# A change to a kernel

A Trainium2 kernel in Tile for eight cores. Each change is traced through the code before it is run; then its result is given, and at the end why.

## The inputs

From the reference program:

~~~python
kernel_name = 'mk_adaln_ffn_d2_seqx_r4_6e4a70'
~~~

The reference program's inputs, by name, type and shape, before any split over the cores:

~~~text
x: bfloat16 [64, 64, 256]
cond_512: bfloat16 [64, 128]
L0_cond_weight: bfloat16 [256, 256]
L0_cond_bias: bfloat16 [256]
L0_cond_affine_w: bfloat16 [256, 128]
L0_cond_affine_b: bfloat16 [256]
L0_ffn_w1: bfloat16 [1024, 256]
L0_ffn_conv_w: bfloat16 [1024, 1, 3]
L0_ffn_conv_b: bfloat16 [1024]
L0_ffn_w2: bfloat16 [256, 1024]
L1_cond_W_dec: bfloat16 [128, 7710]
L1_cond_b_dec: bfloat16 [7710]
L1_cond_V: bfloat16 [30, 256]
L1_ffn_W_fc: bfloat16 [1024, 256]
L1_ffn_ln_w: bfloat16 [1024]
L1_ffn_ln_b: bfloat16 [1024]
L1_ffn_W_proj: bfloat16 [256, 1024]
~~~

## The kernel

This version passes the check below.

~~~python
import contextlib
import numpy as np
import concourse.bass as bass
import concourse.tile as tile
from concourse import mybir
from concourse.kernels.custom_comms.operand import get_peer_info
from concourse.libnrt import ArmIdentity, PhysicalAddress
A = mybir.AluOpType
AF = mybir.ActivationFunctionType
DT = mybir.dt
BF, F32, F16, I16 = DT.bfloat16, DT.float32, DT.float16, DT.int16
PSUM = bass.MemoryType.PSUM
POOL, SP = mybir.EngineType.Pool, mybir.EngineType.SP
NARMS = 256
SCHEDULE = [
    (21, "ACT", -1, 0), (25, "PE", 0, 0), (2, "PE", 1, 0), (26, "ACT", -1, 0), (0, "PE", 2, 0), (4, "DVE", -1, 0),
    (11, "PE", 3, 0), (27, "POOL", -1, 0), (3, "ACT", -1, 0), (1, "DVE", -1, 0), (8, "PE", 4, 0), (12, "DVE", -1, 0),
    (40, "POOL", -1, 0), (111, "PE", 5, 0), (5, "PE", 6, 0), (78, "PE", 0, 0), (9, "ACT", -1, 0), (6, "DVE", -1, 0),
    (103, "PE", 2, 0), (13, "ACT", -1, 0), (86, "PE", 1, 0), (10, "DVE", -1, 0), (104, "ACT", -1, 0), (7, "DVE", -1, 0),
    (87, "DVE", -1, 0), (14, "PE", 6, 1), (79, "DVE", -1, 0), (88, "PE", 3, 0), (131, "POOL", -1, 0), (15, "ACT", -1, 0),
    (28, "PE", 4, 0), (22, "ACT", -1, 0), (80, "PE", 1, 0), (16, "DVE", -1, 0), (29, "DVE", -1, 0), (58, "PE", 2, 0),
    (24, "ACT", -1, 0), (105, "PE", 0, 0), (30, "DVE", -1, 0), (17, "POOL", -1, 0), (82, "PE", 6, 0), (31, "DVE", -1, 0),
    (90, "PE", 4, 0), (130, "POOL", -1, 0), (59, "ACT", -1, 0), (19, "ACT", -1, 0), (41, "DVE", -1, 0), (81, "PE", -1, 0),
    (83, "ACT", -1, 0), (89, "PE", -1, 0), (107, "PE", 2, 0), (91, "ACT", -1, 0), (42, "DVE", -1, 0), (106, "PE", -1, 0),
    (23, "ACT", -1, 0), (84, "DVE", -1, 0), (143, "PE", 6, 0), (129, "POOL", -1, 0), (43, "PE", 4, 0), (92, "DVE", -1, 0),
    (144, "ACT", -1, 0), (76, "PE", -1, 0), (85, "DVE", -1, 0), (53, "ACT", -1, 0), (32, "PE", 1, 0), (93, "DVE", -1, 0),
    (77, "PE", -1, 0), (54, "POOL", -1, 0), (33, "ACT", -1, 0), (94, "DVE", -1, 0), (34, "POOL", -1, 0), (75, "PE", -1, 0),
    (95, "DVE", -1, 0), (96, "DVE", -1, 0), (97, "DVE", -1, 0), (134, "PE", 3, 0), (112, "ACT", -1, 0), (99, "DVE", -1, 0),
    (137, "PE", 6, 0), (98, "DVE", -1, 0), (132, "POOL", -1, 0), (100, "DVE", -1, 0), (115, "PE", 4, 0), (135, "ACT", -1, 0),
    (101, "PE", 1, 0), (116, "DVE", -1, 0), (113, "PE", 5, 0), (138, "ACT", -1, 0), (102, "DVE", -1, 0), (114, "PE", -1, 0),
    (35, "PE", 3, 0), (133, "ACT", -1, 0), (108, "DVE", -1, 0), (136, "POOL", -1, 0), (150, "PE", 4, 0), (36, "DVE", -1, 0),
    (117, "DVE", -1, 0), (145, "PE", 1, 0), (37, "DVE", -1, 0), (109, "DVE", -1, 0), (128, "POOL", -1, 0), (156, "PE", 6, 0),
    (38, "DVE", -1, 0), (118, "DVE", -1, 0), (146, "ACT", -1, 0), (110, "DVE", -1, 0), (162, "PE", 2, 0), (151, "ACT", -1, 0),
    (39, "DVE", -1, 0), (139, "POOL", -1, 0), (119, "DVE", -1, 0), (44, "DVE", -1, 0), (147, "PE", 3, 0), (47, "ACT", -1, 0),
    (121, "DVE", -1, 0), (163, "DVE", -1, 0), (157, "ACT", -1, 0), (152, "PE", 5, 0), (140, "POOL", -1, 0), (120, "DVE", -1, 0),
    (45, "DVE", -1, 0), (148, "ACT", -1, 0), (122, "DVE", -1, 0), (124, "DVE", -1, 0), (46, "PE", 0, 0), (123, "DVE", -1, 0),
    (158, "PE", 1, 0), (153, "ACT", -1, 0), (125, "DVE", -1, 0), (149, "DVE", -1, 0), (20, "DVE", -1, 0), (55, "DVE", -1, 0),
    (126, "PE", 4, 0), (48, "DVE", -1, 0), (159, "ACT", -1, 0), (56, "POOL", -1, 0), (164, "PE", 2, 0), (154, "DVE", -1, 0),
    (127, "DVE", -1, 0), (155, "DVE", -1, 0), (168, "PE", 6, 0), (160, "DVE", -1, 0), (165, "ACT", -1, 0), (50, "DVE", -1, 0),
    (142, "SP", -1, 0), (185, "PE", 3, 0), (161, "DVE", -1, 0), (141, "SP", -1, 0), (51, "DVE", -1, 0), (169, "ACT", -1, 0),
    (173, "PE", 5, 0), (166, "DVE", -1, 0), (186, "ACT", -1, 0), (167, "DVE", -1, 0), (52, "PE", 0, 0), (170, "PE", 4, 0),
    (174, "ACT", -1, 0), (191, "DVE", -1, 0), (63, "DVE", -1, 0), (62, "DVE", -1, 0), (192, "PE", 1, 0), (187, "PE", 2, 0),
    (171, "ACT", -1, 0), (193, "DVE", -1, 0), (194, "DVE", -1, 0), (179, "PE", 6, 0), (196, "DVE", -1, 0), (195, "DVE", -1, 0),
    (198, "ACT", -1, 0), (172, "DVE", -1, 0), (188, "ACT", -1, 0), (197, "DVE", -1, 0), (64, "PE", 3, 0), (199, "PE", 5, 0),
    (180, "DVE", -1, 0), (175, "PE", 0, 0), (65, "ACT", -1, 0), (200, "ACT", -1, 0), (66, "POOL", -1, 0), (189, "DVE", -1, 0),
    (201, "POOL", -1, 0), (202, "DVE", -1, 0), (49, "PE", 1, 0), (181, "PE", 4, 0), (176, "ACT", -1, 0), (203, "DVE", -1, 0),
    (212, "DVE", -1, 0), (213, "POOL", -1, 0), (57, "ACT", -1, 0), (204, "DVE", -1, 0), (182, "ACT", -1, 0), (205, "DVE", -1, 0),
    (60, "PE", 2, 1), (177, "DVE", -1, 0), (214, "POOL", -1, 0), (206, "PE", 3, 0), (215, "DVE", -1, 0), (178, "DVE", -1, 0),
    (61, "ACT", -1, 0), (255, "ACT", -1, 0), (74, "POOL", -1, 0), (183, "DVE", -1, 0), (216, "DVE", -1, 0), (184, "DVE", -1, 0),
    (217, "PE", 6, 0), (207, "DVE", -1, 0), (190, "DVE", -1, 0), (67, "DVE", -1, 0), (223, "DVE", -1, 0), (208, "PE", 5, 0),
    (68, "DVE", -1, 0), (218, "DVE", -1, 0), (224, "PE", 0, 0), (209, "ACT", -1, 0), (69, "DVE", -1, 0), (225, "DVE", -1, 0),
    (219, "PE", 1, 0), (210, "PE", 4, 0), (71, "PE", 2, 0), (220, "ACT", -1, 0), (226, "DVE", -1, 0), (70, "PE", 3, 0),
    (227, "DVE", -1, 0), (211, "ACT", -1, 0), (228, "DVE", -1, 0), (230, "DVE", -1, 0), (221, "PE", 6, 0), (229, "DVE", -1, 0),
    (72, "DVE", -1, 0), (73, "ACT", -1, 0), (231, "PE", 5, 0), (257, "PE", 0, 0), (222, "DVE", -1, 0), (256, "POOL", -1, 0),
    (232, "ACT", -1, 0), (262, "PE", 1, 0), (258, "ACT", -1, 0), (281, "PE", 4, 0), (233, "DVE", -1, 0), (235, "POOL", -1, 0),
    (276, "PE", 2, 0), (263, "ACT", -1, 0), (234, "DVE", -1, 0), (261, "PE", 3, 0), (246, "POOL", -1, 0), (264, "ACT", -1, 0),
    (236, "DVE", -1, 0), (266, "PE", -1, 0), (237, "DVE", -1, 0), (244, "POOL", -1, 0), (277, "ACT", -1, 0), (245, "DVE", -1, 0),
    (238, "PE", 6, 0), (282, "ACT", -1, 0), (259, "DVE", -1, 0), (248, "DVE", -1, 0), (275, "POOL", -1, 0), (283, "ACT", -1, 0),
    (247, "DVE", -1, 0), (267, "DVE", -1, 0), (260, "PE", 5, 0), (265, "PE", -1, 0), (268, "DVE", -1, 0), (249, "PE", 0, 0),
    (278, "ACT", -1, 0), (271, "DVE", -1, 0), (269, "DVE", -1, 0), (239, "DVE", -1, 0), (270, "POOL", -1, 0), (279, "PE", 1, 0),
    (284, "PE", -1, 0), (240, "PE", 2, 0), (250, "DVE", -1, 0), (294, "POOL", -1, 0), (280, "PE", 4, 0), (241, "ACT", -1, 0),
    (272, "DVE", -1, 0), (251, "PE", 3, 0), (242, "PE", 5, 0), (285, "PE", -1, 0), (273, "POOL", -1, 0), (252, "DVE", -1, 0),
    (243, "DVE", -1, 0), (253, "PE", 6, 0), (295, "PE", 0, 0), (286, "ACT", -1, 0), (254, "DVE", -1, 0), (300, "PE", 2, 0),
    (287, "DVE", -1, 0), (296, "ACT", -1, 0), (18, "DVE", -1, 0), (314, "PE", 3, 0), (288, "DVE", -1, 0), (290, "DVE", -1, 0),
    (318, "PE", 5, 0), (289, "POOL", -1, 0), (301, "ACT", -1, 0), (299, "PE", 6, 0), (297, "DVE", -1, 0), (319, "ACT", -1, 0),
    (313, "POOL", -1, 0), (291, "DVE", -1, 0), (274, "SP", -1, 0), (304, "PE", -1, 0), (315, "ACT", -1, 0), (302, "DVE", -1, 0),
    (298, "PE", 1, 0), (292, "POOL", -1, 0), (305, "DVE", -1, 0), (303, "PE", -1, 0), (306, "DVE", -1, 0), (316, "PE", 0, 0),
    (309, "DVE", -1, 0), (320, "PE", -1, 0), (307, "DVE", -1, 0), (317, "PE", 4, 0), (322, "ACT", -1, 0), (323, "DVE", -1, 0),
    (308, "POOL", -1, 0), (321, "PE", -1, 0), (324, "DVE", -1, 0), (310, "DVE", -1, 0), (325, "POOL", -1, 0), (293, "SP", -1, 0),
    (326, "DVE", -1, 0), (311, "POOL", -1, 0), (327, "DVE", -1, 0), (328, "POOL", -1, 0), (312, "SP", -1, 0), (329, "SP", -1, 0),
]
class Plan:
    def __init__(self, start, known):
        self.ops, self.start, self.known = [], start, known
    def op(self, engs, r=(), w=(), ps=None, lat=None, bias=0):
        self.ops.append(dict(engs=engs, r=tuple(r), w=tuple(w), ps=ps, lat=lat))
    def order(self):
        return SCHEDULE
def input_shard_spec():
    b = ("core_a", "core_b", "hbm")
    return {
        "x": (b, None, None),
        "cond_512": (b, None),
        "L0_ffn_w1": (b, None),
        "L0_ffn_w2": (None, b),
        "L1_ffn_W_fc": (b, None),
        "L1_ffn_W_proj": (None, b),
        "L1_ffn_ln_w": (b,),
        "L1_ffn_ln_b": (b,),
    }
def _ranks():
    table = {}
    for k in range(NARMS):
        arm = ArmIdentity(k, n=NARMS)
        table[(arm.node_id_4, arm.logical)] = arm.pa
    return table
def kernel(tc: tile.TileContext, ins: dict, outs: list) -> None:
    nc = tc.nc
    out = outs[0]
    v, s, g, pe = nc.vector, nc.scalar, nc.gpsimd, nc.tensor
    ranks = _ranks()
    PE_, ACT, DVE = mybir.EngineType.PE, mybir.EngineType.Activation, mybir.EngineType.DVE
    with (
        tc.tile_pool(name="const", bufs=1) as cp,
        tc.tile_pool(name="spare", bufs=1, space=PSUM) as sp_,
        tc.manual_schedule(engines={PE_, ACT, DVE, POOL, SP}),
        contextlib.ExitStack() as es,
    ):
        pools = [es.enter_context(tc.tile_pool(name=f"ps{b}", bufs=1, space=PSUM)) for b in range(7)]
        def T(shape, dt, name):
            return cp.tile(shape, dt, name=name)
        def bank(b, shape, dt=F32):
            per = 512 if dt == F32 else 1024
            n = int(np.prod(shape[1:]))
            assert n <= per
            t = pools[b].tile([128, per], dt, name="ps")[0:shape[0], 0:n]
            if len(shape) == 3:
                t = t.rearrange("p (a b) -> p a b", b=shape[2])
            elif len(shape) == 4:
                t = t.rearrange("p (a b c) -> p a b c", b=shape[2], c=shape[3])
            return t
        aff = T([128, 2, 128], BF, "aff")
        cond = T([8, 128], BF, "cond")
        wt = T([128, 2, 256], BF, "wt")
        x = T([128, 4, 256], BF, "x")
        wsh = [T([128, 256], BF, f"wsh{i}") for i in range(4)]
        wds = T([128, 960], BF, "wds")
        wtail = T([128, 30], BF, "wtail")
        bds = T([64, 960], BF, "bds")
        Us = T([64, 960], BF, "Us")
        Uf = T([64, 960], F32, "Uf")
        landc = T([128, 8, 8], BF, "landc")
        udram = nc.dram_tensor("u_rows", [8, 8, 960], BF)
        V = T([30, 256], BF, "V")
        cw = T([128, 8, 3], BF, "cw")
        cb = T([128, 8], BF, "cb")
        lnw = T([128, 1], BF, "lnw")
        lnb = T([128, 1], BF, "lnb")
        affb = T([128, 2], BF, "affb")
        biasT = T([128, 2], BF, "biasT")
        bdec2 = T([30, 1], BF, "bdec2")
        landm = [T([1, 8, n], F32, f"landm{n}") for n in (1, 3)]
        land1 = T([128, 8, 256], BF, "land1")
        land2 = T([128, 8, 256], BF, "land2")
        land3 = T([128, 8, 386], BF, "land3")
        lands = T([128, 8, 4], F32, "lands")
        land = [T([128, 8, 256], BF, f"dst{t}") for t in range(4)]
        junk = T([128, 512], BF, "junk")
        epsd = T([128, 1], F32, "epsd")
        ident = T([128, 128], BF, "ident")
        identf = T([128, 128], F32, "identf")
        onesf = T([128, 128], F32, "onesf")
        onesb = T([128, 128], BF, "onesb")
        mhalf = T([128, 1], F32, "mhalf")
        lneps = T([128, 1], F32, "lneps")
        g2 = T([128, 3, 8, 128], BF, "g2")
        msq = T([128, 4], F32, "msq")
        Vp = T([128, 2, 128], BF, "Vp")
        U = T([128, 2, 8, 128], BF, "U")
        u256 = T([128, 8], F32, "u256")
        hpad = T([128, 8, 8, 66], BF, "hpad")
        diag = T([128, 8, 3, 128], BF, "diag")
        y = T([128, 4, 257], F32, "y")
        gt = T([128, 4, 8, 129], BF, "gt")
        pay = T([128, 386], BF, "pay")
        pw = T([128, 256], BF, "pw")
        csum = T([128, 4], F32, "csum")
        wide = T([128, 512], BF, "wide")
        nsync, nact, npool = nc.sync.dma_start, s.dma_start, g.dma_start
        nsync(wsh[0][:], ins["L0_ffn_w1"][:, :])
        nact(aff[:], ins["L0_cond_affine_w"][:, :].rearrange("(j p) w -> p j w", p=128))
        nsync(cond[:], ins["cond_512"][:, :])
        nact(wt[:], ins["L0_cond_weight"][:, :].rearrange("(j p) c -> p j c", p=128))
        nsync(affb[:], ins["L0_cond_affine_b"][:].rearrange("(j p) -> p j", p=128))
        nsync(x[:], ins["x"][:, :, :].rearrange("b s c -> (b s) c").rearrange("(t p) c -> p t c", p=128))
        nsync(wsh[1][:].rearrange("p (d h) -> p d h", d=2), ins["L0_ffn_w2"][:, :].rearrange("(d p) h -> p d h", p=128))
        nsync(wsh[2][:], ins["L1_ffn_W_fc"][:, :])
        nsync(wsh[3][:].rearrange("p (d h) -> p d h", d=2), ins["L1_ffn_W_proj"][:, :].rearrange("(d p) h -> p d h", p=128))
        nsync(V[:], ins["L1_cond_V"][:, :])
        nsync(lnw[:], ins["L1_ffn_ln_w"][:].rearrange("(p o) -> p o", o=1))
        nsync(lnb[:], ins["L1_ffn_ln_b"][:].rearrange("(p o) -> p o", o=1))
        nsync(cb[:], ins["L0_ffn_conv_b"][:].rearrange("(j p) -> p j", p=128))
        nsync(bdec2[:], ins["L1_cond_b_dec"][7680:7710].rearrange("(p o) -> p o", o=1))
        nsync(wtail[:], ins["L1_cond_W_dec"][:, 7680:7710])
        rank = nc.sync.partition_id()
        nsync(wds[:], ins["L1_cond_W_dec"][:, bass.ds(rank * 960, 960)])
        nsync(bds[:], ins["L1_cond_b_dec"][bass.ds(rank * 960, 960)].rearrange("(o c) -> o c", o=1).to_broadcast([64, 960]))
        v.memset(epsd[:], 1e-8)
        v.memset(wide[:], 0.0)
        s.activation(junk[0:1, 0:1], epsd[0:1, :], AF.Sqrt)
        g.memset(ident[:], 0.0)
        g.affine_select(out=ident[:], in_=ident[:], compare_op=A.not_equal, fill=1.0, base=0, pattern=[[-1, 128]], channel_multiplier=1)
        cc_ = es.enter_context(tc.collective(
            replica_groups=[list(range(8))],
            shared_outs=[l[:] for l in [*landm, landc, land1, land2, land3, lands, *land]] + [udram[:, :, :]], sems=13))
        npool(biasT[:], ins["L0_cond_bias"][:].rearrange("(j p) -> p j", p=128))
        npool(cw[:], ins["L0_ffn_conv_w"][:, :, :].rearrange("(j p) o k -> p j (o k)", p=128))
        v.memset(onesf[:], 1.0)
        v.memset(onesb[:], 1.0)
        v.memset(mhalf[:], -0.5)
        v.memset(hpad[:].rearrange("p j b s -> p (j b) s")[:, :, 0:66:65], 0.0)
        v.memset(Vp[:], 0.0)
        v.memset(u256[:], 0.0)
        v.memset(gt[:, :, :, 128:129], 1.0)
        v.memset(y[:, :, 256:257], 1e-5)
        v.memset(pay[:, 384:386], 1.0)
        v.memset(lneps[:], 1e-5)
        spare = sp_.tile([128, 512], F32, name="spare")
        def filler():
            pe.matmul(spare[:], lhsT=wide[:, 0:128], rhs=wide[:], start=True, stop=True)
        PS = {}
        plan = Plan(
            {"PE": 12320, "ACT": 11660, "DVE": 9800, "POOL": 12000, "SP": 16500},
            dict(w0=11550, cond=11850, aff=11950, wt=12850, affb=13000, x=13300, biasT=14100, w1=14400, w2=14600, w3=15400, cw=15100, V=15500,
                 lnw=15600, lnb=15700, cb=16200, bd2=16400, wtail=16600, wds=18600, bds=19000, idle0=17100, idle1=17100, idle2=17100, ident=9350))
        op = plan.op
        gain = float(1.0 / np.sqrt(128).astype(np.float32))
        def one(eng, dur, fn, **kw):
            op({eng: (dur, fn)}, **kw)
        affT = T([128, 2, 128], BF, "affT")
        condT = T([128, 8], BF, "condT")
        wT = T([128, 2, 256], BF, "wT")
        wsq = T([128, 2, 256], BF, "wsq")
        st = T([128, 2, 8], F32, "st")
        st2 = T([128, 2, 8], BF, "st2")
        affbf = T([128, 2], F32, "affbf")
        cbf = T([128, 8], F32, "cbf")
        absacc = T([128, 4], F32, "absacc")
        msend = T([128, 4], F32, "msend")
        ms = T([128, 4], F32, "ms")
        mr = T([128, 4], F32, "mr")
        junk2 = T([128, 256], BF, "junk2")
        lnf = T([128, 2], F32, "lnf")
        qi4 = T([128, 4, 256], I16, "qi4")
        q4 = T([128, 4, 256], BF, "q4")
        w1s = T([128, 256], BF, "w1s")
        w2s = T([128, 256], BF, "w2s")
        fs = T([128, 2, 128], BF, "fs")
        xmT = T([128, 2, 8, 64], BF, "xmT")
        dsq = T([128, 2, 8], F32, "dsq")
        dcoT = T([128, 4, 8], BF, "dcoT")
        Ds = T([128, 4, 256], F32, "Ds")
        xq = T([128, 4, 256], BF, "xq")
        xqT = T([128, 2, 4, 128], BF, "xqT")
        am = T([128, 4], F32, "am")
        sc = T([128, 4], F32, "sc")
        sd = T([128, 4], F32, "sd")
        qi = T([128, 4, 256], I16, "qi")
        def tr_many(dst, srcs, idn=None):
            for d, a in zip(dst, srcs):
                pe.transpose(d, a, ident[:] if idn is None else idn)
        one("PE", 116, lambda: pe.transpose(PS["pcond"], cond[:], ident[0:8, 0:8]), r=["cond", "ident"], ps=("pcond", [128, 8], BF))
        op({"DVE": (69, lambda: v.tensor_copy(condT[:], PS["pcond"])), "ACT": (60, lambda: s.copy(condT[:], PS["pcond"]))}, r=["pcond"], w=["condT"])
        def share(k, dst, src, n=16):
            cc_.remote_dma_broadcast_einops(dst[:], src, remote_sem=cc_.sems[k], repeat="R p f -> S p R f")
            cc_.wait_inc(cc_.sems[k], n, acquire=[dst[:]])
        one("PE", 220, lambda: [pe.transpose(PS["paff"][:, j, :], aff[:, j, :], ident[:]) for j in range(2)], r=["aff", "ident"], ps=("paff", [128, 2, 128], BF))
        op({"DVE": (198, lambda: v.tensor_copy(affT[:], PS["paff"])), "ACT": (264, lambda: s.copy(affT[:], PS["paff"]))}, r=["paff"], w=["affT"])
        op({"DVE": (70, lambda: v.tensor_copy(affbf[:], affb[:])), "ACT": (60, lambda: s.copy(affbf[:], affb[:]))}, r=["affb"], w=["affbf"])
        one("PE", 50, lambda: [pe.matmul(PS["pst"][:, j, :], lhsT=affT[:, j, :], rhs=condT[:], start=True, stop=True) for j in range(2)], r=["affT", "condT"], ps=("pst", [128, 2, 8], F32))
        def f_st():
            for j in range(2):
                v.tensor_scalar(st[:, j, :], PS["pst"][:, j, :], gain, affbf[:, j:j + 1], A.mult, A.add)
        one("DVE", 266, f_st, r=["pst", "affbf"], w=["st"])
        one("DVE", 85, lambda: v.tensor_tensor(st2[:], st[:], st[:], A.mult), r=["st"], w=["st2"])
        for cc in range(2):
            one("PE", 214, lambda cc=cc: [pe.transpose(PS[f"pwt{cc}"][:, oc * 128:(oc + 1) * 128], wt[:, oc, cc * 128:(cc + 1) * 128], ident[:]) for oc in range(2)],
                r=["wt", "ident"], ps=(f"pwt{cc}", [128, 256], BF))
            sq = lambda cc=cc: s.square(wsq[:, cc, :], PS[f"pwt{cc}"])
            cp_ = lambda cc=cc: v.tensor_copy(wT[:, cc, :], PS[f"pwt{cc}"])
            if cc == 0:
                one("ACT", 264, sq, r=["pwt0"], w=["wsq", "wsq0"])
                one("DVE", 198, cp_, r=["pwt0", "wsq0"], w=["wT"])
            else:
                one("DVE", 198, cp_, r=["pwt1"], w=["wT", "wT1"])
                one("ACT", 264, sq, r=["pwt1", "wT1"], w=["wsq"])
        def f_sumsq():
            for oc in range(2):
                for cc in range(2):
                    pe.matmul(PS["psq"][:, oc, :], lhsT=wsq[:, cc, oc * 128:(oc + 1) * 128], rhs=st2[:, cc, :], start=cc == 0, stop=cc == 1)
        one("PE", 108, f_sumsq, r=["wsq", "st2"], ps=("psq", [128, 2, 8], F32))
        one("ACT", 158, lambda: s.activation(dsq[:], PS["psq"], AF.Sqrt, bias=epsd[:]), r=["psq"], w=["dsq"])
        def f_dco():
            with nc.allow_low_precision(reason="bf16 matmul operand"):
                v.reciprocal(dcoT[:, 0:2, :], dsq[:])
        one("DVE", 169, f_dco, r=["dsq"], w=["dcoT"])
        fb = lambda e: e.tensor_tensor(dcoT[:, 2:4, :], dsq[:], biasT[:].unsqueeze(2).to_broadcast([128, 2, 8]), A.mult)
        op({"DVE": (85, lambda: fb(v)), "POOL": (130, lambda: fb(g))}, r=["dsq", "biasT"], w=["bcoT"])
        one("DVE", 135, lambda: v.tensor_copy(identf[:], ident[:]), r=["ident"], w=["identf"], bias=-3000)
        op({"DVE": (73, lambda: v.tensor_copy(cbf[:], cb[:])), "ACT": (60, lambda: s.copy(cbf[:], cb[:]))}, r=["cb"], w=["cbf"])
        def f_lnf(cp_):
            cp_(lnf[:, 0:1], lnw[:])
            cp_(lnf[:, 1:2], lnb[:])
        op({"DVE": (140, lambda: f_lnf(v.tensor_copy)), "ACT": (120, lambda: f_lnf(s.copy))}, r=["lnw", "lnb"], w=["lnf"])
        def f_abs(i):
            return lambda: s.activation(junk2[:], wsh[i][:], AF.Abs, accum_out=absacc[:, i:i + 1])
        for i in range(4):
            one("ACT", 400, f_abs(i), r=[f"w{i}"], w=[f"abs{min(i, 1)}"])
        for k in range(2):
            i0, n = ((0, 1), (1, 3))[k]
            one("PE", 420 if k == 0 else 217, lambda i0=i0, n=n, k=k: pe.matmul(PS[f"pms{k}"], lhsT=onesf[:], rhs=absacc[:, i0:i0 + n], start=True, stop=True), r=[f"abs{k}"], ps=(f"pms{k}", [128, n], F32))
            one("ACT", 53, lambda i0=i0, n=n, k=k: s.mul(msend[:, i0:i0 + n], PS[f"pms{k}"], 2.0 ** -18), r=[f"pms{k}"], w=[f"msend{k}"])
            one("POOL", 60, lambda i0=i0, n=n, k=k: share(k, landm[k], msend[0:1, i0:i0 + n]), r=[f"msend{k}"], w=[f"landm{k}"], lat=2000)
            one("PE", 220 if k == 0 else 265, lambda n=n, k=k: pe.matmul(PS[f"pmr{k}"], lhsT=onesf[0:1, :], rhs=landm[k][:].rearrange("p r n -> p (r n)"), start=True, stop=True),
                r=[f"landm{k}"], ps=(f"pmr{k}", [128, 8 * n], F32))
            w_ = ms[:, i0:i0 + n]
            one("DVE", 66 if k == 0 else 95, lambda w_=w_, n=n, k=k: v.tensor_reduce(w_, PS[f"pmr{k}"].rearrange("p (r n) -> p n r", n=n), mybir.AxisListType.X, A.add), r=[f"pmr{k}"], w=[f"msa{k}"])
            one("DVE", 66, lambda k=k: v.tensor_scalar(ms[:, k:k + 1], ms[:, k:k + 1], 1e-5, None, A.max), r=[f"msa{k}"], w=[f"ms{k}", f"msb{k}"])
            if k:
                one("DVE", 66, lambda: v.tensor_scalar(ms[:, 2:4], ms[:, 2:4], 1e-6, None, A.add), r=["msa1"], w=["msb1"])
            one("DVE", 80, lambda w_=w_, i0=i0, n=n: v.reciprocal(mr[:, i0:i0 + n], w_), r=[f"msb{k}"], w=[f"mr{k}"])
        one("POOL", 60, lambda: share(9, landc, condT[:]), r=["condT"], w=["landc"], lat=2500, bias=-2000)
        for i in range(4):
            op({"DVE": (263, lambda i=i: v.tensor_scalar(qi4[:, i, :], wsh[i][:], mr[:, i:i + 1], None, A.mult)),
                "ACT": (400, lambda i=i: s.activation(qi4[:, i, :], wsh[i][:], AF.Identity, scale=mr[:, i:i + 1]))}, r=[f"mr{min(i, 1)}", f"w{i}"], w=[f"qi4{i}"])
            one("DVE", 196, lambda i=i: v.tensor_scalar(q4[:, i, :], qi4[:, i, :], -1.0, 1.0, A.max, A.min), r=[f"qi4{i}"], w=[f"q{i}"])
            one("PE", 241 if i == 0 else 132, lambda i=i: [pe.transpose(PS[f"pq{i}"][:, d, :], q4[:, i, d * 128:(d + 1) * 128], ident[:]) for d in range(2)], r=[f"q{i}"], ps=(f"pq{i}", [128, 2, 128], BF))
        two = lambda fa, fd, da, dd, **kw: op({"ACT": (da, fa), "DVE": (dd, fd)}, **kw)
        flat = lambda i: PS[f"pq{i}"].rearrange("p d q -> p (d q)")
        two(lambda: s.copy(w1s[:], flat(0)), lambda: v.tensor_copy(w1s[:], flat(0)), 264, 198, r=["pq0"], w=["w1s"])
        one("POOL", 60, lambda: share(2, land1, w1s[:]), r=["w1s"], w=["land1"], lat=2600)
        two(lambda: s.copy(w2s[:], flat(1)), lambda: v.tensor_copy(w2s[:], flat(1)), 264, 198, r=["pq1"], w=["w2s"])
        one("POOL", 60, lambda: share(3, land2, w2s[:]), r=["w2s"], w=["land2"], lat=2600)
        fsf = fs[:].rearrange("p d q -> p (d q)")
        two(lambda: s.copy(fsf, flat(2)), lambda: v.tensor_copy(fsf, flat(2)), 264, 198, r=["pq2"], w=["fs"])
        one("PE", 80, lambda: [pe.transpose(PS["pV"][:, cc, :], V[:, cc * 128:(cc + 1) * 128], ident[0:30, 0:30]) for cc in range(2)], r=["V"], ps=("pV", [128, 2, 30], BF))
        op({"DVE": (96, lambda: v.tensor_copy(Vp[:, :, 0:30], PS["pV"])), "ACT": (105, lambda: s.copy(Vp[:, :, 0:30], PS["pV"]))}, r=["pV"], w=["Vp"])
        one("PE", 140, lambda: [pe.matmul(PS["pG"], lhsT=Vp[:, cc, :], rhs=fs[:, cc, :], start=cc == 0, stop=cc == 1) for cc in range(2)], r=["Vp", "fs"], ps=("pG", [128, 128], F32))
        two(lambda: s.copy(pay[:, 0:128], PS["pG"]), lambda: v.tensor_copy(pay[:, 0:128], PS["pG"]), 158, 198, r=["pG"], w=["pay"])
        op({"DVE": (258, lambda: v.tensor_scalar(pay[:, 128:384], flat(3), lnf[:, 0:1], None, A.mult)), "ACT": (358, lambda: s.activation(pay[:, 128:384], flat(3), AF.Identity, scale=lnf[:, 0:1]))}, r=["pq3", "lnf"], w=["pw", "pay"])
        op({"DVE": (258, lambda: v.tensor_scalar(pw[:], flat(3), lnf[:, 1:2], None, A.mult)), "ACT": (358, lambda: s.activation(pw[:], flat(3), AF.Identity, scale=lnf[:, 1:2]))}, r=["pq3", "lnf"], w=["pw"])
        one("PE", 90, lambda: [pe.matmul(PS["pcs"][:, c:c + 1], lhsT=(pay[:, 128:384] if c < 2 else pw)[:, c % 2 * 128:c % 2 * 128 + 128], rhs=onesb[:, 0:1], start=True, stop=True) for c in range(4)], r=["pw"], ps=("pcs", [128, 4], F32))
        op({"ACT": (53, lambda: s.copy(csum[:], PS["pcs"])), "DVE": (66, lambda: v.tensor_copy(csum[:], PS["pcs"]))}, r=["pcs"], w=["csum"])
        one("POOL", 60, lambda: share(12, lands, csum[:]), r=["csum"], w=["lands"], lat=2300)
        bc = T([128, 4], F32, "bc")
        bh = T([128, 2, 4], BF, "bh")
        one("DVE", 100, lambda: v.tensor_reduce(bc[:], lands[:].rearrange("p r n -> p n r"), mybir.AxisListType.X, A.add), r=["lands"], w=["bc"])
        one("DVE", 66, lambda: v.tensor_copy(bh[:, 0, :], bc[:]), r=["bc"], w=["bh", "bh0"])
        one("DVE", 66, lambda: v.tensor_tensor(bh[:, 1, :], bc[:], bh[:, 0, :], A.subtract), r=["bh0"], w=["bh"])
        C = T([128, 256], F32, "C")
        for k, name in enumerate("BC"):
            def f_bv(name=name, k=k):
                for c in range(2):
                    for q in range(2):
                        pe.matmul(PS["pv" + name][:, c * 128:(c + 1) * 128], lhsT=bh[:, q, 2 * k + c:2 * k + c + 1].to_broadcast([128, 128]), rhs=ident[:], start=q == 0, stop=q == 1)
            one("PE", 264, f_bv, r=["bh"], ps=("pv" + name, [128, 256], F32))
        B = T([128, 256], F32, "B")
        two(lambda: s.copy(B[:], PS["pvB"]), lambda: v.tensor_copy(B[:], PS["pvB"]), 264, 331, r=["pvB"], w=["B"])
        two(lambda: s.copy(C[:], PS["pvC"]), lambda: v.tensor_copy(C[:], PS["pvC"]), 264, 331, r=["pvC"], w=["C"])
        one("POOL", 60, lambda: share(4, land3, pay[:]), r=["pay"], w=["land3"], lat=3700)
        for i in range(3):
            one("PE", 427, filler, r=[f"idle{i}"], w=[f"warm{i}"])
        def per_batch(dst, t, c, start):
            for q in range(2):
                for oc in range(2):
                    pe.matmul(dst[q * 64:(q + 1) * 64, oc * 128:(oc + 1) * 128], lhsT=dcoT[:, c + oc, 2 * t + q:2 * t + q + 1].to_broadcast([128, 64]), rhs=ident[:], start=start, stop=start or oc == 1)
        for h in range(2):
            for t in (2 * h, 2 * h + 1):
                one("PE", 136 if t else 214, lambda t=t: [pe.transpose(PS[f"pxt{t}"][:, cc, :], x[:, t, cc * 128:(cc + 1) * 128], ident[:]) for cc in range(2)], r=["x", "ident"], ps=(f"pxt{t}", [128, 2, 128], BF))
                def f_xm(t=t):
                    for cc in range(2):
                        for q in range(2):
                            s.activation(xmT[:, cc, 2 * t + q, :], PS[f"pxt{t}"][:, cc, q * 64:(q + 1) * 64], AF.Identity, scale=st[:, cc, 2 * t + q:2 * t + q + 1])
                op({"DVE": (335, lambda t=t: v.tensor_tensor(
                    xmT[:, :, 2 * t:2 * t + 2, :], PS[f"pxt{t}"].rearrange("p c (b s) -> p c b s", s=64),
                    st[:, :, 2 * t:2 * t + 2].unsqueeze(3).to_broadcast([128, 2, 2, 64]), A.mult)), "ACT": (800, f_xm)}, r=[f"pxt{t}", "st"], w=[f"xmT{t}"])
                def f_xw(t=t):
                    for cc in range(2):
                        pe.matmul(PS[f"py{t}"], lhsT=xmT[:, cc, 2 * t:2 * t + 2, :].rearrange("p b s -> p (b s)"), rhs=wT[:, cc, :], start=cc == 0, stop=False)
                one("PE", 216, f_xw, r=[f"xmT{t}", "wT"], ps=(f"py{t}", [128, 256], F32))
                one("PE", 112 if t < 2 else 214, lambda t=t: per_batch(PS[f"py{t}"], t, 2, False), r=["bcoT", "ident"], w=[f"py{t}"])
                one("PE", 112 if t < 2 else 214, lambda t=t: per_batch(PS[f"pd{t}"], t, 0, True), r=["dcoT", "ident"], ps=(f"pd{t}", [128, 256], F32))
                op({"ACT": (264, lambda t=t: s.copy(Ds[:, t, :], PS[f"pd{t}"])), "DVE": (331, lambda t=t: v.tensor_copy(Ds[:, t, :], PS[f"pd{t}"]))}, r=[f"pd{t}"], w=[f"Ds{t}"])
                one("DVE", 335, lambda t=t: v.tensor_tensor(y[:, t, 0:256], PS[f"py{t}"], Ds[:, t, :], A.mult), r=[f"py{t}", f"Ds{t}"], w=[f"y{t}"])
                one("DVE", 336, lambda t=t: v.tensor_reduce(am[:, t:t + 1], y[:, t, :], mybir.AxisListType.X, A.max, apply_absolute_value=True), r=[f"y{t}"], w=[f"am{h}"])
            one("DVE", 66, lambda h=h: v.tensor_scalar(am[:, 2 * h:2 * h + 2], am[:, 2 * h:2 * h + 2], 1.0 / 127, 256.0 / 127, A.mult, A.min), r=[f"am{h}"], w=[f"ams{h}"])
            one("DVE", 70, lambda h=h: v.reciprocal(sc[:, 2 * h:2 * h + 2], am[:, 2 * h:2 * h + 2]), r=[f"ams{h}"], w=[f"sc{h}"])
            one("DVE", 66, lambda h=h: v.tensor_scalar(sd[:, 2 * h:2 * h + 2], am[:, 2 * h:2 * h + 2], ms[:, 0:1], None, A.mult), r=[f"ams{h}", "ms0"], w=[f"sd{h}"])
            for i in range(2):
                t = 2 * h + i
                one("DVE", 263, lambda t=t: v.tensor_scalar(qi[:, t, :], y[:, t, 0:256], sc[:, t:t + 1], 127.0, A.mult, A.min), r=[f"y{t}", f"sc{h}"], w=[f"qi{t}"])
                one("DVE", 196, lambda t=t: v.tensor_scalar(xq[:, t, :], qi[:, t, :], -127.0, sd[:, t:t + 1], A.max, A.mult), r=[f"qi{t}", f"sd{h}"], w=[f"xq{h}"])
            def f_xqt(h=h):
                for i in range(2):
                    for cc in range(2):
                        pe.transpose(PS[f"pxq{h}"][:, cc, i, :], xq[:, 2 * h + i, cc * 128:(cc + 1) * 128], ident[:])
            one("PE", 310 if h == 0 else 264, f_xqt, r=[f"xq{h}"] + (["warm0", "warm1", "warm2"] if h == 0 else []), ps=(f"pxq{h}", [128, 2, 2, 128], BF))
            xd = xqT[:, :, 2 * h:2 * h + 2, :]
            two(lambda h=h, xd=xd: s.copy(xd, PS[f"pxq{h}"]), lambda h=h, xd=xd: v.tensor_copy(xd, PS[f"pxq{h}"]), 478, 331, r=[f"pxq{h}"], w=[f"xqT{h}"])
        def diag_part(j0, j1):
            n = (j1 - j0) * 3
            g.affine_select(
                out=diag[:, j0:j1].rearrange("p j k q -> p (j k) q"), in_=cw[:, j0:j1].rearrange("p j k -> p (j k)").unsqueeze(2).to_broadcast([128, n, 128]),
                compare_op=A.is_equal, fill=0.0, base=0, pattern=[[0, n], [-1, 128]], channel_multiplier=1)
        for jj in range(4):
            one("POOL", 830, lambda jj=jj: diag_part(2 * jj, 2 * jj + 2), r=["cw"], w=[f"diag{jj}"])
        one("POOL", 1335, lambda: g.memset(U[:, :, :, 30:128], 0.0), w=["Upad"], bias=-4000)
        one("ACT", 1380, lambda: s.activation(junk[0:1, 0:1], epsd[0:1, :], AF.Silu), r=["dsq"], w=["tsilu"], lat=0)
        for i in range(2):
            one("PE", 355 if i == 0 else 355, lambda i=i: pe.matmul(PS[f"pu{i}"], lhsT=landc[:].rearrange("p r b -> p (r b)"), rhs=wds[:, i * 480:(i + 1) * 480], start=True, stop=True), r=["landc", "wds"], ps=(f"pu{i}", [64, 480], F32))
            op({"DVE": (569, lambda i=i: v.tensor_copy(Uf[:, i * 480:(i + 1) * 480], PS[f"pu{i}"])), "ACT": (450, lambda i=i: s.copy(Uf[:, i * 480:(i + 1) * 480], PS[f"pu{i}"]))}, r=[f"pu{i}"], w=[f"Uf{i}"])
            one("POOL", 1080, lambda i=i: g.tensor_tensor(Us[:, i * 480:(i + 1) * 480], Uf[:, i * 480:(i + 1) * 480], bds[:, i * 480:(i + 1) * 480], A.add), r=[f"Uf{i}", "bds"], w=["Us"])
        def u_share():
            inc = cc_.remote_dma_broadcast_einops(udram[:, :, :], Us[:], remote_sem=cc_.sems[10], rearrange="R (S b) f -> S b R f")
            cc_.wait_inc(cc_.sems[10], inc, acquire=[udram[:, :, :]])
        one("POOL", 60, u_share, r=["Us"], w=["udram"], lat=3000)
        for c in range(2):
            one("SP", 400, lambda c=c: nsync(U[:, c, :, 0:30], udram[:, 4 * c:4 * c + 4, :].rearrange("b r (i k) -> (r i) b k", k=30)), r=["udram", "Upad"], w=["U"], lat=2600)
        bd2f = T([30, 1], F32, "bd2f")
        one("PE", 91, lambda: pe.matmul(PS["pu2"], lhsT=wtail[:], rhs=condT[:], start=True, stop=True), r=["wtail", "condT"], ps=("pu2", [30, 8], F32))
        def f_u2(alt):
            if alt:
                s.copy(bd2f[:], bdec2[:])
                s.activation(u256[0:30, :], PS["pu2"], AF.Identity, bias=bd2f[:])
            else:
                v.tensor_copy(bd2f[:], bdec2[:])
                v.tensor_scalar(u256[0:30, :], PS["pu2"], bd2f[:], None, A.add)
        op({"DVE": (330, lambda: f_u2(0)), "ACT": (377, lambda: f_u2(1))}, r=["pu2", "bd2"], w=["u256"])
        hs = [T([128, 8, 256], BF, f"hs{h}") for h in range(2)]
        M = [T([128, 2, 256], BF, f"M{h}") for h in range(2)]
        ab = [T([128, 2, 256], BF, f"ab{n}") for n in range(8)]
        mm = [T([128, 256], BF, f"mm{h}") for h in range(2)]
        amx = [T([128, 2], F32, f"amx{h}") for h in range(2)]
        sch = [T([128, 2], F32, f"sch{h}") for h in range(2)]
        shl = [T([128, 2, 2], BF, f"shl{h}") for h in range(2)]
        s2 = [T([128, 2], F32, f"s2{h}") for h in range(2)]
        scB = [T([128, 256], F32, f"scB{h}") for h in range(2)]
        hqi = [T([128, 8, 256], I16, f"hqi{h}") for h in range(2)]
        hq = [T([128, 8, 256], BF, f"hq{h}") for h in range(2)]
        x1 = T([128, 4, 256], BF, "x1")
        x1c = T([128, 4, 256], F32, "x1c")
        x1T = T([128, 2, 4, 128], BF, "x1T")
        zT = T([128, 4, 128], BF, "zT")
        for n in range(8):
            h, jj = n // 4, n % 4
            def f_ffn1(n=n, h=h, jj=jj):
                for i in range(2):
                    for cc in range(2):
                        pe.matmul(PS[f"pf{n}"][:, i, :], lhsT=land1[:, 2 * jj + i, cc * 128:(cc + 1) * 128], rhs=xqT[:, cc, 2 * h:2 * h + 2, :].rearrange("p t q -> p (t q)"), start=cc == 0, stop=cc == 1)
            one("PE", 524, f_ffn1, r=["land1", f"xqT{h}"], ps=(f"pf{n}", [128, 2, 256], F32))
            hd = hpad[:, 2 * jj:2 * jj + 2, 4 * h:4 * h + 4, 1:65]
            sv = lambda n=n: PS[f"pf{n}"].rearrange("p i (b q) -> p i b q", q=64)
            two(lambda hd=hd, sv=sv: s.copy(hd, sv()), lambda hd=hd, sv=sv: v.tensor_copy(hd, sv()), 478, 598, r=[f"pf{n}"], w=[f"hp{n}"])
            def f_conv(n=n, h=h, jj=jj):
                for i in range(2):
                    j = 2 * jj + i
                    for k in range(3):
                        pe.matmul(PS[f"pc{n}"][:, i, :].rearrange("p (b q) -> p b q", q=64), lhsT=diag[:, j, k, :], rhs=hpad[:, j, 4 * h:4 * h + 4, k:k + 64], start=k == 0, stop=k == 2)
            one("PE", 786, f_conv, r=[f"hp{n}", f"diag{jj}"], ps=(f"pc{n}", [128, 2, 256], F32))
            def f_silu(n=n, h=h, jj=jj):
                for i in range(2):
                    j = 2 * jj + i
                    s.activation(hs[h][:, j, :], PS[f"pc{n}"][:, i, :], AF.Silu, bias=cbf[:, j:j + 1])
            one("ACT", 716, f_silu, r=[f"pc{n}", "tsilu", "cbf"], w=[f"hs{n}"])
            if jj == 0:
                one("DVE", 202, lambda h=h: v.tensor_scalar(M[h][:].bitcast(I16), hs[h][:, 0:2, :].bitcast(I16), 0x7FFF, None, A.bitwise_and), r=[f"hs{n}"], w=[f"M{n}"])
            else:
                one("DVE", 202, lambda n=n, h=h, jj=jj: v.tensor_scalar(ab[n][:].bitcast(I16), hs[h][:, 2 * jj:2 * jj + 2, :].bitcast(I16), 0x7FFF, None, A.bitwise_and), r=[f"hs{n}"], w=[f"ab{n}"])
                one("DVE", 335, lambda n=n, h=h: v.tensor_tensor(M[h][:], M[h][:], ab[n][:], A.max), r=[f"ab{n}", f"M{n - 1}"], w=[f"M{n}"])
        for h in range(2):
            one("DVE", 202, lambda h=h: v.tensor_tensor(mm[h][:], M[h][:, 0, :], M[h][:, 1, :], A.max), r=[f"M{4 * h + 3}"], w=[f"mm{h}"])
            one("PE", 130, lambda h=h: [pe.transpose(PS[f"pmm{h}"][:, t, :], mm[h][:, t * 128:(t + 1) * 128], ident[:]) for t in range(2)], r=[f"mm{h}"], ps=(f"pmm{h}", [128, 2, 128], BF))
            one("DVE", 340, lambda h=h: v.tensor_reduce(amx[h][:], PS[f"pmm{h}"], mybir.AxisListType.X, A.max), r=[f"pmm{h}"], w=[f"amx{h}"])
            one("DVE", 66, lambda h=h: v.tensor_scalar(amx[h][:], amx[h][:], 1.0 / 127, 1e-5 / 127, A.mult, A.max), r=[f"amx{h}"], w=[f"amc{h}"])
            def f_high(h=h):
                with nc.allow_low_precision(reason="high half"):
                    v.reciprocal(shl[h][:, 0, :], amx[h][:])
            one("DVE", 70, lambda h=h: v.reciprocal(sch[h][:], amx[h][:]), r=[f"amc{h}"], w=[f"scf{h}"])
            one("DVE", 70, f_high, r=[f"amc{h}"], w=[f"sch{h}", f"sca{h}"])
            one("DVE", 66, lambda h=h: v.tensor_tensor(shl[h][:, 1, :], sch[h][:], shl[h][:, 0, :], A.subtract), r=[f"scf{h}", f"sca{h}"], w=[f"sch{h}"])
            op({"DVE": (66, lambda h=h: v.tensor_scalar(s2[h][:], amx[h][:], ms[:, 1:2], None, A.mult)), "ACT": (150, lambda h=h: s.activation(s2[h][:], amx[h][:], AF.Identity, scale=ms[:, 1:2]))}, r=[f"amc{h}", "ms1"], w=[f"s2{h}"])
            one("PE", 240, lambda h=h: [pe.matmul(PS[f"pscb{h}"][:, t, :], lhsT=shl[h][:, q, t:t + 1].to_broadcast([128, 128]), rhs=ident[:], start=q == 0, stop=q == 1) for t in range(2) for q in range(2)],
                r=[f"sch{h}", "ident"], ps=(f"pscb{h}", [128, 2, 128], F32))
            two(lambda h=h: s.copy(scB[h][:], PS[f"pscb{h}"].rearrange("p t q -> p (t q)")), lambda h=h: v.tensor_copy(scB[h][:], PS[f"pscb{h}"].rearrange("p t q -> p (t q)")), 264, 331,
                r=[f"pscb{h}"], w=[f"scB{h}"])
            for i in range(2):
                t, tok = 2 * h + i, slice(i * 128, i * 128 + 128)
                for c, (j0, j1) in enumerate(((0, 3), (3, 6), (6, 8))):
                    f = lambda e, h=h, tok=tok, j0=j0, j1=j1: e.tensor_tensor(hqi[h][:, j0:j1, tok], hs[h][:, j0:j1, tok], scB[h][:, tok].unsqueeze(1).to_broadcast([128, j1 - j0, 128]), A.mult)
                    k = (j1 - j0) * 128
                    op({"DVE": (70 + int(1.04 * k), lambda f=f: f(v)), "POOL": (30 + int(2.2 * k), lambda f=f: f(g))}, r=[f"scB{h}"] + [f"hs{4 * h + q}" for q in range(4)], w=[f"hqi{t}_{c}"])
                for j0, j1 in ((0, 3), (3, 8)):
                    one("DVE", 70 + int(0.26 * (j1 - j0) * 128), lambda h=h, tok=tok, j0=j0, j1=j1: v.tensor_scalar(hq[h][:, j0:j1, tok], hqi[h][:, j0:j1, tok], -127.0, 127.0, A.max, A.min),
                        r=[f"hqi{t}_0"] if j0 == 0 else [f"hqi{t}_1", f"hqi{t}_2"], w=[f"hq{t}"])
                def f_ffn2(t=t, h=h, tok=tok):
                    for j in range(8):
                        pe.matmul(PS[f"pf2{t}"], lhsT=hq[h][:, j, tok], rhs=land2[:, j, :], start=j == 0, stop=j == 7)
                one("PE", 1048, f_ffn2, r=[f"hq{t}", "land2"], ps=(f"pf2{t}", [128, 256], F32))
                one("DVE", 396, lambda t=t, h=h, i=i: v.scalar_tensor_tensor(x1[:, t, :], PS[f"pf2{t}"], s2[h][:, i:i + 1], x[:, t, :], A.mult, A.add), r=[f"pf2{t}", f"s2{h}", "x"], w=[f"x1{t}"])
                one("PE", 130, lambda t=t: [pe.transpose(PS[f"px1{t}"][:, cc, :], x1[:, t, cc * 128:(cc + 1) * 128], ident[:]) for cc in range(2)], r=[f"x1{t}"], ps=(f"px1{t}", [128, 2, 128], BF))
                two(lambda t=t: s.copy(x1T[:, :, t, :], PS[f"px1{t}"]), lambda t=t: v.tensor_copy(x1T[:, :, t, :], PS[f"px1{t}"]), 264, 198, r=[f"px1{t}"], w=[f"x1T{t}"])
                def f_z(t=t):
                    for q in range(2):
                        for cc in range(2):
                            pe.matmul(PS[f"pz{t}"][:, q, :], lhsT=U[:, cc, 2 * t + q, :], rhs=x1T[:, cc, t, q * 64:(q + 1) * 64], start=cc == 0, stop=cc == 1)
                one("PE", 132, f_z, r=["U", f"x1T{t}"], ps=(f"pz{t}", [128, 2, 64], F32))
                def f_za(t=t):
                    for q in range(2):
                        s.activation(zT[:, t, q * 64:(q + 1) * 64], PS[f"pz{t}"][:, q, :], AF.Identity, bias=u256[:, 2 * t + q:2 * t + q + 1])
                op({"DVE": (202, lambda t=t: v.tensor_tensor(zT[:, t, :].rearrange("k (b s) -> k b s", s=64), PS[f"pz{t}"], u256[:, 2 * t:2 * t + 2].unsqueeze(2).to_broadcast([128, 2, 64]), A.add)), "ACT": (400, f_za)},
                    r=[f"pz{t}", "u256"], w=[f"zT{t}"])
        o = T([128, 4, 256], BF, "o")
        nmu = T([128, 4], F32, "nmu")
        gq = T([128, 4], F32, "gq")
        e_ = T([128, 4, 256], F32, "e")
        gd = T([128, 128], F32, "gd")
        var = T([128, 4], F32, "var")
        rstd = T([128, 4], F32, "rstd")
        one("ACT", 1380, lambda: s.activation(junk[0:1, 0:1], epsd[0:1, :], AF.Gelu), r=[f"hs{n}" for n in range(8)], w=["tgelu"], lat=0)
        rows = out[:, :, :].rearrange("b s c -> (b s) c").rearrange("(r t p) c -> p r t c", t=4, p=128)
        def send(t):
            for arm in tc.SwitchCoreId([POOL], n=NARMS):
                r, node = arm.logical % 8, arm.node_id_4
                base = arm.logical - r
                root = ranks[(node, base)]
                if r:
                    peer = get_peer_info(arm.pa, root)
                    cc_.remote_dma(land[t][:, r, :], o[:, t, :], remote_sem=cc_.sems[5 + t], pid=peer.peer_pid,
                                   routing_id=peer.peer_routing_id, dma_engine_mask=peer.peer_dma_mask,
                                   local_sem=cc_.sems[11] if t == 3 else None)
                    if t == 3:
                        cc_.wait_inc(cc_.sems[11], peer.peer_dma_mask.bit_count(), acquire_for_writing=[o[:, t, :]], block_collective=True)
                else:
                    if t == 0:
                        cc_.wait_entry_barrier(synchronizes=[l[:] for l in land])
                    inc = sum(get_peer_info(ranks[(node, base + q)], arm.pa).peer_dma_mask.bit_count() for q in range(1, 8))
                    cc_.wait_inc(cc_.sems[5 + t], inc, acquire=[land[t][:]])
        def store(t):
            for arm in tc.SwitchCoreId([SP], n=NARMS):
                if arm.logical % 8 == 0:
                    nc.sync.dma_start(rows[:, 0, t, :], o[:, t, :])
                    nc.sync.dma_start(rows[:, 1:8, t, :], land[t][:, 1:8, :])
        for t in range(4):
            one("POOL", 630, lambda t=t: g.tensor_tensor(x1c[:, t, :], x1[:, t, :], C[:], A.add), r=[f"x1{t}", "C"], w=[f"x1c{t}"])
            for a in range(2):
                def f_fc(t=t, a=a):
                    for i in range(4):
                        pe.matmul(PS[f"pg{t}{a}"][:, i, :], lhsT=land3[:, 4 * a + i, 0:128], rhs=zT[:, t, :], start=True, stop=True)
                one("PE", 260, f_fc, r=["land3", f"zT{t}"], ps=(f"pg{t}{a}", [128, 4, 128], F32))
                one("ACT", 478, lambda t=t, a=a: s.activation(gt[:, t, 4 * a:4 * a + 4, 0:128], PS[f"pg{t}{a}"], AF.Gelu), r=[f"pg{t}{a}", "tgelu"], w=[f"gt{t}{a}"])
                def f_proj(t=t, a=a):
                    for j in range(4 * a, 4 * a + 4):
                        pe.matmul(PS[f"pp{t}"][:, 0:257], lhsT=gt[:, t, j, 0:128], rhs=land3[:, j, 128:385], start=j == 0, stop=j == 7)
                def f_gram(t=t, a=a):
                    for j in range(4 * a, 4 * a + 4):
                        pe.matmul(PS[f"pq2{t}"], lhsT=gt[:, t, j, 0:128], rhs=gt[:, t, j, :], start=j == 0, stop=j == 7)
                if t < 3:
                    gv, qv = gt[:, t, 4 * a:4 * a + 4, 0:128], g2[:, t, 4 * a:4 * a + 4, :]
                    op({"ACT": (520, lambda gv=gv, qv=qv: s.square(qv, gv)), "DVE": (335, lambda gv=gv, qv=qv: v.tensor_tensor(qv, gv, gv, A.mult)),
                        "POOL": (1150, lambda gv=gv, qv=qv: g.tensor_tensor(qv, gv, gv, A.mult))}, r=[f"gt{t}{a}"], w=[f"g2{t}{a}"])
                    def f_stat(t=t, a=a):
                        for j in range(4 * a, 4 * a + 4):
                            pe.matmul(PS[f"pq2{t}"][:, 0:1], lhsT=g2[:, t, j, :], rhs=onesb[:, 0:1], start=j == 0, stop=j == 7)
                    stat = (88, f_stat, [f"g2{t}{a}"], 1)
                else:
                    stat = (268, f_gram, [f"gt{t}{a}"], 129)
                if a == 0:
                    one("PE", stat[0], stat[1], r=stat[2], ps=(f"pq2{t}", [128, stat[3]], F32))
                    one("PE", 524, f_proj, r=[f"gt{t}0", "land3"], ps=(f"pp{t}", [128, 258], F32))
                else:
                    one("PE", stat[0], stat[1], r=stat[2], w=[f"pq2{t}"])
                    one("PE", 528, f_proj, r=[f"gt{t}1", "land3"], w=[f"pp{t}"])
            if t < 3:
                op({"DVE": (66, lambda t=t: v.tensor_scalar(nmu[:, t:t + 1], PS[f"pp{t}"][:, 256:257], -(2.0 ** -10), None, A.mult)), "ACT": (53, lambda t=t: s.mul(nmu[:, t:t + 1], PS[f"pp{t}"][:, 256:257], -(2.0 ** -10)))}, r=[f"pp{t}"], w=[f"mu{t}"])
                one("DVE", 130, lambda t=t: v.scalar_tensor_tensor(msq[:, t:t + 1], nmu[:, t:t + 1], nmu[:, t:t + 1], lneps[:], A.mult, A.subtract), r=[f"mu{t}"], w=[f"msq{t}"])
                one("DVE", 70, lambda t=t: v.scalar_tensor_tensor(var[:, t:t + 1], PS[f"pq2{t}"], 2.0 ** -10, msq[:, t:t + 1], A.mult, A.subtract), r=[f"pq2{t}", f"msq{t}"], w=[f"var{t}"])
            else:
                op({"DVE": (66, lambda t=t: v.tensor_scalar(nmu[:, t:t + 1], PS[f"pq2{t}"][:, 128:129], -(2.0 ** -10), None, A.mult)), "ACT": (53, lambda t=t: s.mul(nmu[:, t:t + 1], PS[f"pq2{t}"][:, 128:129], -(2.0 ** -10)))}, r=[f"pq2{t}"], w=[f"mu{t}"])
                one("DVE", 270, lambda t=t: v.tensor_tensor_reduce(gd[:], PS[f"pq2{t}"][:, 0:128], identf[:], 2.0 ** -10, 1e-5, A.mult, A.add, gq[:, t:t + 1]), r=[f"pq2{t}", "identf"], w=[f"gq{t}"])
                one("DVE", 130, lambda t=t: v.scalar_tensor_tensor(var[:, t:t + 1], nmu[:, t:t + 1], nmu[:, t:t + 1], gq[:, t:t + 1], A.mult, A.subtract, reverse1=True), r=[f"gq{t}", f"mu{t}"], w=[f"var{t}"])
            one("POOL", 505, lambda t=t: g.tensor_tensor(rstd[:, t:t + 1], var[:, t:t + 1], mhalf[:], A.pow), r=[f"var{t}"], w=[f"rstd{t}"])
            one("DVE", 396, lambda t=t: v.scalar_tensor_tensor(e_[:, t, :], B[:], nmu[:, t:t + 1], PS[f"pp{t}"][:, 0:256], A.mult, A.add), r=[f"pp{t}", f"mu{t}", "B"], w=[f"e{t}"])
            one("DVE", 396, lambda t=t: v.scalar_tensor_tensor(o[:, t, :], e_[:, t, :], rstd[:, t:t + 1], x1c[:, t, :], A.mult, A.add), r=[f"e{t}", f"rstd{t}", f"x1c{t}"], w=[f"o{t}"])
            one("POOL", 450, lambda t=t: send(t), r=[f"o{t}"] + ([f"sent{t - 1}"] if t in (1, 2) else []), w=[f"sent{t}"], lat=1750)
            one("SP", 1100, lambda t=t: store(t), r=[f"sent{t}"] + ([f"stored{t - 1}"] if t else []), w=[f"stored{t}"], lat=0)
        for _ in range(7):
            filler()
        for k, eng, b, fill in plan.order():
            op = plan.ops[k]
            for _ in range(fill):
                filler()
            if op["ps"]:
                PS[op["ps"][0]] = bank(b, op["ps"][1], op["ps"][2])
            op["engs"][eng][1]()
~~~

## The check

Each version is built for the chip and then run in the instruction-level simulator with its race detector on. The run must end, and the outputs must be finite and agree with the reference within bounds. A version can fail by a data race, a semaphore race, a deadlock, NaN or inf, wrong values, a read of memory that it has not written, or a refusal by the build. The simulator fills memory that was never written with NaN and refuses most reads of bytes that still belong to an earlier tile. Tile gives a tile its slot at its first write; tiles of one tag take their slots in the order in which the code first writes them, while other ready work may be reordered; a deadlock over slots is found when the kernel is built.

## Change 1, to the kernel above

~~~diff
--- before.py
+++ after.py
@@ -192,7 +192,7 @@
         g.affine_select(out=ident[:], in_=ident[:], compare_op=A.not_equal, fill=1.0, base=0, pattern=[[-1, 128]], channel_multiplier=1)
         cc_ = es.enter_context(tc.collective(
             replica_groups=[list(range(8))],
-            shared_outs=[l[:] for l in [*landm, landc, land1, land2, land3, lands, *land]] + [udram[:, :, :]], sems=13))
+            shared_outs=[l[:] for l in [*landm, landc, land1, land2, land3, lands, *land]] + [udram[:, :, :]], sems=14))
         npool(biasT[:], ins["L0_cond_bias"][:].rearrange("(j p) -> p j", p=128))
         npool(cw[:], ins["L0_ffn_conv_w"][:, :, :].rearrange("(j p) o k -> p j (o k)", p=128))
         v.memset(onesf[:], 1.0)
@@ -517,9 +517,10 @@
                     peer = get_peer_info(arm.pa, root)
                     cc_.remote_dma(land[t][:, r, :], o[:, t, :], remote_sem=cc_.sems[5 + t], pid=peer.peer_pid,
                                    routing_id=peer.peer_routing_id, dma_engine_mask=peer.peer_dma_mask,
-                                   local_sem=cc_.sems[11] if t == 3 else None)
+                                   local_sem=cc_.sems[{1: 11, 2: 13}[t]] if t in (1, 2) else None)
                     if t == 3:
-                        cc_.wait_inc(cc_.sems[11], peer.peer_dma_mask.bit_count(), acquire_for_writing=[o[:, t, :]], block_collective=True)
+                        for q, slot in ((1, 11), (2, 13)):
+                            cc_.wait_inc(cc_.sems[slot], peer.peer_dma_mask.bit_count(), acquire_for_writing=[o[:, q, :]], block_collective=True)
                 else:
                     if t == 0:
                         cc_.wait_entry_barrier(synchronizes=[l[:] for l in land])
@@ -571,8 +572,8 @@
             one("POOL", 505, lambda t=t: g.tensor_tensor(rstd[:, t:t + 1], var[:, t:t + 1], mhalf[:], A.pow), r=[f"var{t}"], w=[f"rstd{t}"])
             one("DVE", 396, lambda t=t: v.scalar_tensor_tensor(e_[:, t, :], B[:], nmu[:, t:t + 1], PS[f"pp{t}"][:, 0:256], A.mult, A.add), r=[f"pp{t}", f"mu{t}", "B"], w=[f"e{t}"])
             one("DVE", 396, lambda t=t: v.scalar_tensor_tensor(o[:, t, :], e_[:, t, :], rstd[:, t:t + 1], x1c[:, t, :], A.mult, A.add), r=[f"e{t}", f"rstd{t}", f"x1c{t}"], w=[f"o{t}"])
-            one("POOL", 450, lambda t=t: send(t), r=[f"o{t}"] + ([f"sent{t - 1}"] if t in (1, 2) else []), w=[f"sent{t}"], lat=1750)
-            one("SP", 1100, lambda t=t: store(t), r=[f"sent{t}"] + ([f"stored{t - 1}"] if t else []), w=[f"stored{t}"], lat=0)
+            one("POOL", 450, lambda t=t: send(t), r=[f"o{t}"], w=[f"sent{t}"], lat=1750)
+            one("SP", 1456, lambda t=t: store(t), r=[f"sent{t}"] + ([f"stored{t - 1}"] if t else []), w=[f"stored{t}"], lat=0)
         for _ in range(7):
             filler()
         for k, eng, b, fill in plan.order():
~~~

### Trace

1. Hunk by hunk.
 - Hunk 1: `sems=13` becomes `sems=14`, so index 13 exists.
 - Hunk 2: in `send(t)` on non-root cores, `local_sem` moves from t=3 (index 11) to t=1 (index 11) and t=2 (index 13). At t=3, two waits on 11 and 13 acquire `o[:, 1, :]` and `o[:, 2, :]`; the wait acquiring `o[:, 3, :]` is gone.
 - Hunk 3: the plan's `sent{t-1}` dependency is dropped, and the store's estimate becomes 1456.

2. Does hunk 3 change what is emitted? `Plan.op` stores `r`, but the final loop reads only `op["ps"]` and `op["engs"][eng][1]()`, and `order()` returns the fixed `SCHEDULE`. No `op(...)` call is added or removed, so indices hold: 273, 292, 311, 328 are the sends and 274, 293, 312, 329 the stores. Hunk 3 emits nothing different.

3. Are semaphore indices distinct? `share` uses k=0,1 for `landm`, 2, 3, 4, 9 and 12; `u_share` uses 10; the sends use 5+t = 5..8 remotely; 11 is local. Index 13 has no other user, and `sems=14` gives indices 0..13. One more semaphore is small against the 256 on the core, of which some are reserved.

4. Counts on a non-root core, say r=3. Pool order in `SCHEDULE` is 273, 292, 311, 328, so t=0,1,2,3.
 - t=0: `{1: 11, 2: 13}[t]` is guarded by `if t in (1, 2)`; Python evaluates the condition first, so there is no KeyError, and `local_sem` is None.
 - t=1: index 11 rises by the DMA's engine count.
 - t=2: index 13 likewise.
 - t=3: None; then waits on 11 and 13 for `peer.peer_dma_mask.bit_count()`.
 The peer is computed from the same `arm.pa` and `root` every trip, so the mask agrees. Each semaphore has one DMA and one wait, so no other increment can satisfy either. No semaphore race follows.

5. Can the waits hang? Both DMAs are issued earlier on the same Pool stream, by ops 292 and 311, before 328. Nothing in their completion needs anything after 328 on the sender. The root arm's code does not name 11 or 13; it waits on 5+t for seven senders, and at t=0 passes the entry barrier as before. The t=3 DMA is issued before the two waits, so the root's wait on index 8 is fed.

6. Does acquiring `o[:, 1, :]` and `o[:, 2, :]` for writing build a cycle with the stores? SP order is 274, 293, 312, 329. In `SCHEDULE`, 293 precedes 328, while 312 follows it. If the acquire counts as a write, send(3) follows store(1), which depends on send(1): no cycle. Store(2) then follows send(3), which never waits on store(2): again an edge in program order. This can delay store(2) but not close a loop. The acquire writes no bytes, so values are unaffected.

7. Is the source of the t=3 transfer now unprotected? No wait written in the kernel covers the read of `o[:, 3, :]` on the sender. The only writer of `o` is the DVE `scalar_tensor_tensor(o[:, t, :], ...)`, once per t, before send(t). No later instruction writes `o[:, 3, :]`, and the `const` pool has no tile taking its slot afterwards. Slices 0, 1 and 2 had no local wait written in the kernel before either. Nothing conflicting is left unordered.

8. Can the sender end with the t=3 transfer still in flight, and does that reach an output? The skill's DMA page says a semaphore write lands after every earlier write of that SDMA engine; the last send now lies outside any local wait written in the kernel. The data's consumer is the root, whose `wait_inc(cc_.sems[5 + t], inc, acquire=[land[t][:]])` holds until all seven transfers have landed, before `store(3)` reads `land[3][:, 1:8, :]`. What `block_collective=True` demands at the collective's exit is not in the printed lines; the flag is still given, on two waits. This remains the open risk.

9. Does the root's `rows[:, 0, t, :]` store still see `o`? DVE writes it, SP reads it, and Tile orders that through the tile's access history; no `local_sem` took part on the root.

10. Weighing: counts, indices and order close. The riskiest new access is the remote read of `o[:, 3, :]` with no `local_sem` named in the kernel; it is closed by the absence of any later writer and by the root's `acquire=[land[t][:]]`. A check by the builder or race detector at the collective's exit is the residual danger. The forecast is a pass.

Verdict before the run: it passes the check (chance of passing: 70 in 100).

### Result

The version passed the check.

## Why change 1 passed

A near version failed with a semaphore race:

~~~text
concourse.bass_interp.WorkerRaceCondition: Worker process crashed during simulation: 5 (exit code 1), 6 (exit code 1), 7 (exit code 1), 8 (exit code 1)
Worker 5 raised bass_rust.SemaphoreRace: Pool (I-5212) waits for semaphore $112 collective_11_88 >= 7, which can be met part-way through Pool (I-1660) (incremented it to 8): on hardware the wait may pass before all of it has landed.
(The other workers' errors are in this exception's `raised`, and on stderr.)
~~~

From that version to this one (the hunks that bear on the fault; one other is left out):

~~~diff
--- before.py
+++ after.py
@@ -193,5 +193,5 @@
         cc_ = es.enter_context(tc.collective(
             replica_groups=[list(range(8))],
-            shared_outs=[l[:] for l in [*landm, landc, land1, land2, land3, lands, *land]] + [udram[:, :, :]], sems=13))
+            shared_outs=[l[:] for l in [*landm, landc, land1, land2, land3, lands, *land]] + [udram[:, :, :]], sems=14))
         npool(biasT[:], ins["L0_cond_bias"][:].rearrange("(j p) -> p j", p=128))
         npool(cw[:], ins["L0_ffn_conv_w"][:, :, :].rearrange("(j p) o k -> p j (o k)", p=128))
@@ -518,9 +518,8 @@
                     cc_.remote_dma(land[t][:, r, :], o[:, t, :], remote_sem=cc_.sems[5 + t], pid=peer.peer_pid,
                                    routing_id=peer.peer_routing_id, dma_engine_mask=peer.peer_dma_mask,
-                                   local_sem=cc_.sems[11] if t == 2 else None)
-                    if t == 2:
-                        cc_.wait_inc(cc_.sems[11], peer.peer_dma_mask.bit_count() - 1, acquire_for_writing=[o[:, t, :]])
-                    elif t == 3:
-                        cc_.wait_inc(cc_.sems[11], 1, acquire_for_writing=[o[:, 2, :]], block_collective=True)
+                                   local_sem=cc_.sems[{1: 11, 2: 13}[t]] if t in (1, 2) else None)
+                    if t == 3:
+                        for q, slot in ((1, 11), (2, 13)):
+                            cc_.wait_inc(cc_.sems[slot], peer.peer_dma_mask.bit_count(), acquire_for_writing=[o[:, q, :]], block_collective=True)
                 else:
                     if t == 0:
~~~

The place most likely to break is the pairing of each local completion with its wait. On a non-root core the t=1 send raises index 11 and the t=2 send raises index 13, through `local_sem=cc_.sems[{1: 11, 2: 13}[t]] if t in (1, 2) else None`. Each slot is announced once, with the full `peer.peer_dma_mask.bit_count()`. No proper part of a transfer can therefore meet its wait. `sems=14` provides index 13.

The near version named index 11 as `local_sem` only at t=2 and split the announcement into `bit_count() - 1` and then 1. The message reports a wait for 7 that can be met part-way through a Pool instruction that brought the semaphore to 8. The semaphore's name, `collective_11_88`, gives index 11, which only the t=2 send names as its `local_sem` there. So I-1660 is that send, its mask has 8 engines, and the 7 is `bit_count() - 1`.

The rule stands in the message and in the Trainium skill's DMA page: engines finish independently, so an intermediate value does not tell which bytes have landed. The t=3 send has no `local_sem` named in the kernel, but no printed line rewrites `o[:, 3, :]`, and the root's `acquire=[land[t][:]]` covers the arrival.

On a chip. No chip run of this version is shown, and a pass in the simulator leaves that open.

The trace in hindsight. Step 4 decided it: one transfer and one full count per slot. Step 6 is false where it says "This can delay store(2)": `acquire_for_writing` holds later writes of the buffer, not store(2)'s read of `o[:, 2, :]`; the waits also stand under `if r:`, while the store acts only where `arm.logical % 8 == 0`. Its conclusion of no cycle holds. Steps 5 and 8 are false where they let the root's `wait_inc` itself wait or hold: without `block_collective=True` it only declares the count, and the read of `land[t]` in store(t) is what waits for it. Their conclusions hold. Recounted, the indices 0 to 13, the Pool order 273, 292, 311, 328, and 293 before 328 before 312 are right. Step 8 left the collective's exit to unprinted lines; the pass settles that the checker accepts a t=3 send without a `local_sem` named in the kernel.

To carry over. When local completion semaphores of remote transfers are moved or split, check that every announced wait counts whole transfers on that slot, each with its full engine count, and that the increments of any transfer it does not count are ordered after the wait or after the counted increments, since a target that ends inside a transfer can be met part-way through it.
